# A change to a kernel

A Trainium2 kernel in raw Bass. Each change is traced through the code before it is run; then its result is given, and at the end why.

## The inputs

From the reference program:

~~~python
kernel_name = 'mk_vit_tower_d2_tok_img768_r4_d5325d'
~~~

The reference program's inputs, by name, type and shape:

~~~text
x: float32 [2, 32, 128, 128]
L0_tok_conv_w: float32 [128, 32, 8, 8]
L0_tok_conv_b: float32 [128]
L0_tok_ln1_g: float32 [2, 128]
L0_tok_ln1_b: float32 [2, 128]
L0_tok_qkv_w: float32 [2, 128, 1536]
L0_tok_out_w: float32 [2, 512, 128]
L0_tok_out_b: float32 [2, 128]
L0_tok_ln2_g: float32 [2, 128]
L0_tok_ln2_b: float32 [2, 128]
L0_tok_ff1_w: float32 [2, 128, 512]
L0_tok_ff1_b: float32 [2, 512]
L0_tok_ff2_w: float32 [2, 512, 128]
L0_tok_ff2_b: float32 [2, 128]
L0_tok_lnf_g: float32 [128]
L0_tok_lnf_b: float32 [128]
L0_tok_head_w: float32 [128, 192]
L0_tok_head_b: float32 [192]
L0_attn_w_in: float32 [768, 192]
L0_attn_w_conv: float32 [384, 1, 4]
L0_attn_b_conv: float32 [384]
L0_attn_w_xproj: float32 [44, 384]
L0_attn_w_dt: float32 [384, 12]
L0_attn_b_dt: float32 [384]
L0_attn_A_log: float32 [384, 16]
L0_attn_D_param: float32 [384]
L0_attn_w_out: float32 [192, 384]
L0_attn_w_norm: float32 [192]
L0_ffn_Wg: float32 [128, 192]
L0_ffn_e_bias: float32 [128]
L0_ffn_W_gate_up: float32 [128, 192, 928]
L0_ffn_W_down: float32 [128, 464, 192]
L0_ffn_Wsg: float32 [192, 928]
L0_ffn_Wsu: float32 [192, 928]
L0_ffn_Wsd: float32 [928, 192]
L1_attn_ln_gamma: float32 [192]
L1_attn_ln_beta: float32 [192]
L1_attn_wq: float32 [12, 64, 192]
L1_attn_wk: float32 [12, 64, 192]
L1_attn_xi: float32 [768, 192]
L1_ffn_switch_w: float32 [192, 8]
L1_ffn_switch_b: float32 [8]
L1_ffn_w1: float32 [8, 192, 768]
L1_ffn_b1: float32 [8, 768]
L1_ffn_w2: float32 [8, 768, 192]
L1_ffn_b2: float32 [8, 192]
~~~

## The kernel

This version passes the check below. Parts that the changes do not touch are left out, as marked.

~~~python
from contextlib import ExitStack
import numpy as np
import concourse.bass as bass
from concourse import mybir
from concourse.alu_op_type import AluOpType as ALU
fp32 = mybir.dt.float32
f32r = mybir.dt.float32r
u32 = mybir.dt.uint32
ACT = mybir.ActivationFunctionType
AX = mybir.AxisListType
P = 128
BATCH, SEQ = 2, 256
NT = BATCH * SEQ
T = NT // P
TB = SEQ // P
D = 192
DK, DC = 96, 2
EPS = 1e-5
BANK = 512
class Shared:
    def __init__(self, nc, ctx):
        self.nc = nc
        self.h = ctx.enter_context(nc.sbuf_tensor("h", [P, T, D], fp32))
        self.u = ctx.enter_context(nc.sbuf_tensor("u", [P, T, D], fp32))
        self.uT = ctx.enter_context(nc.sbuf_tensor("uT", [DK, DC, NT], fp32))
        self.ident = ctx.enter_context(nc.sbuf_tensor("ident", [P, P], fp32))
        self.ones = ctx.enter_context(nc.sbuf_tensor("ones", [P, P], fp32))
        self.neghalf = ctx.enter_context(nc.sbuf_tensor("neghalf", [P, T], fp32))
        self.stats = ctx.enter_context(nc.sbuf_tensor("stats", [P, T, 6], fp32))
        self.mv = ctx.enter_context(nc.sbuf_tensor("mv", [P, T, 2], fp32))
        self.var = ctx.enter_context(nc.sbuf_tensor("var", [P, T], fp32))
        self.rstd = ctx.enter_context(nc.sbuf_tensor("rstd", [P, T], fp32))
        self.ps = ctx.enter_context(nc.psum_tensor("ps", [P, 8, BANK], fp32))
        self.stage_semaphores = []
    def stage_semaphore(self, name):
        self.stage_semaphores.append(self.nc.alloc_semaphore(name))
        return self.stage_semaphores[-1]
    def end_stage(self):
        self.nc.clear_and_free_semaphores(self.stage_semaphores)
        self.stage_semaphores = []
        self.nc.all_engine_barrier()
def setup_stage(nc, s):
    consts_set = s.stage_semaphore("consts_set")
    with nc.Block() as block:
        @block.gpsimd
        def _(pool):
            pool.memset(s.ident[:, :], 0.0).then_inc(consts_set, 1)
            pool.memset(s.ones[:, :], 1.0).then_inc(consts_set, 1)
            pool.memset(s.neghalf[:, :], -0.5).then_inc(consts_set, 1)
            pool.wait_ge(consts_set, 3)
            pool.affine_select(out=s.ident[:, :], in_=s.ident[:, :], compare_op=ALU.not_equal,
                               fill=1.0, base=0, pattern=[[-1, P]], channel_multiplier=1)
def ln_vector(dve, s, y, x, n, var_ready, rstd_ready):
# ... lines 54 to 61 left out
    for t in range(T):
        last = dve.tensor_scalar(y[:, t, :], x[:, t, :], s.mv[:, t, 0:1], s.rstd[:, t:t + 1],
                                 ALU.subtract, ALU.mult)
    return last
def ln_pool(pool, s, n, var_ready, rstd_ready):
    pool.wait_ge(var_ready, n + 1)
    pool.tensor_tensor(s.rstd[:, :], s.var[:, :], s.neghalf[:, :], ALU.pow).then_inc(rstd_ready, 1)
def transpose_u(pe, s):
    for c in range(DC):
        for t in range(T):
            last = pe.transpose(s.ps[0:DK, c, t * P:(t + 1) * P], s.u[:, t, c * DK:(c + 1) * DK],
                                s.ident[:, :])
    return last
TD = 128
HEADS, DH = 8, 64
INNER = HEADS * DH
IC = INNER // P
KC = 2048 // P
FM = 512
FC = FM // P
LAYERS = 2
def tok_stage(nc, s, a):
    ctx = ExitStack()
    with ctx:
        def sb(name, shape):
            return ctx.enter_context(nc.sbuf_tensor(name, shape, fp32))
        def sem(name):
            return s.stage_semaphore(name)
# ... lines 90 to 117 left out
        ps = s.ps
# ... lines 119 to 151 left out
        with nc.Block() as block:
            @block.sync
            def _(sp):
                patch_v = a["patches"].rearrange("(k p) t -> p k t", p=P)
                conv_v = a["conv_w"].rearrange("(k p) d -> p k d", p=P)
                for g in range(4):
                    lot = slice(g * KC // 4, (g + 1) * KC // 4)
                    sp.dma_start(conv_w[:, lot, :], conv_v[:, lot, :]).then_inc(patch_in[g], 16)
                    sp.dma_start(patches[:, lot, :], patch_v[:, lot, :]).then_inc(patch_in[g], 16)
                sp.dma_start(conv_b[:, :], a["conv_b"]).then_inc(head_in, 16)
                sp.dma_start(lnf[:, :], a["tok_lnf"]).then_inc(head_in, 16)
# ... lines 163 to 173 left out
            def _(pool):
                pool.memset(ctxT[:, :, :, :], 0.0).then_inc(ctx_zeroed, 1)
                with pool.Fori(0, 2 * LAYERS + 1) as n:
                    ln_pool(pool, s, n, var_ready, rstd_ready)
# ... lines 178 to 190 left out
                def transpose_y(n):
                    pe.wait_ge(y_ready, n + 1)
                    for t in range(T):
                        last = pe.transpose(ps[:, 0, t * P:(t + 1) * P], y[:, t, :], s.ident[:, :])
                    last.then_inc(y_transposed, 1)
                    pe.wait_ge(yT_ready, n + 1)
# ... lines 197 to 266 left out
            def _(dve):
# ... lines 268 to 271 left out
                def normalise(n, gain, shift):
                    ln_vector(dve, s, y, x, n, var_ready, rstd_ready).then_inc(y_ready, 1)
                    dve.wait_ge(y_transposed, n + 1)
                    dve.tensor_scalar(yT[:, :], ps[:, 0, :], gain, shift, ALU.mult, ALU.add).then_inc(yT_ready, 1)
                with dve.Fori(0, LAYERS) as l:
# ... lines 277 to 282 left out
                    for t in range(T):
                        bank = ps[:, (5 + t) % 8, :].rearrange("p (h d) -> p h d", h=HEADS)
                        dve.wait_ge(q_scores, l * T + t + 1)
                        dve.reduce_max(qmax[:, t, :], bank, AX.X)
                        dve.drain()
                        dve.tensor_tensor(q[:, t, :].rearrange("p (h d) -> p h d", h=HEADS), bank,
                                          qmax[:, t, :].unsqueeze(2).broadcast_to((P, HEADS, DH)),
                                          ALU.subtract).then_inc(q_shifted, 1)
                    for t in range(T):
                        head = q[:, t, :].rearrange("p (h d) -> p h d", h=HEADS)
# ... lines 293 to 334 left out
            def _(act):
                with act.Fori(0, LAYERS) as l:
                    for c in range(IC):
                        act.wait_ge(k_max, l * IC + c + 1)
                        for b in range(BATCH):
                            last = act.activation(kT[:, c, b * SEQ:(b + 1) * SEQ], ps[:, 1 + c, b * SEQ:(b + 1) * SEQ],
                                                  ACT.Exp, bias=kneg[:, c, b:b + 1], accum_out=ksum[:, c, b:b + 1])
                        last.then_inc(k_exp, 1)
                    for t in range(T):
                        act.wait_ge(q_shifted, l * T + t + 1)
                        act.activation(q[:, t, :], q[:, t, :], ACT.Exp).then_inc(q_exp, 1)
                    for t in range(T):
                        act.wait_ge(v_product, l * T + t + 1)
                        act.copy(v[:, t, :], ps[:, 1 + t, :]).then_inc(v_ready, 1)
                    for m in range(FC):
                        act.wait_ge(hid_product, l * FC + m + 1)
                        act.activation(hidT[:, m, :], ps[:, 1 + m, :], ACT.Gelu, bias=cols[:, 4 + m:5 + m]).then_inc(hid_ready, 1)
DIN = 2 * D
MC = DIN // P
NS = 16
KW = 4
R = (D + 15) // 16
PAD = KW - 1
def mamba_stage(nc, s, a):
    ctx = ExitStack()
    with ctx:
        def sb(name, shape):
            return ctx.enter_context(nc.sbuf_tensor(name, shape, fp32))
        def sem(name):
            return s.stage_semaphore(name)
# ... lines 365 to 387 left out
        bc_dram = nc.dram_tensor("bc_rows", [2 * NS, NT], fp32).ap()
        ps = s.ps
# ... lines 390 to 416 left out
        with nc.Block() as block:
# ... lines 418 to 435 left out
            def _(pool):
                pool.memset(xp[:, :, :, 0:PAD], 0.0).then_inc(pad_zeroed, 1)
                for n in range(2):
                    ln_pool(pool, s, n, var_ready, rstd_ready)
            @block.tensor
            def _(pe):
# ... lines 442 to 450 left out
                pe.wait_ge(xc_ready, MC)
                for bank, lo, hi in ((0, 0, R), (1, R, R + 2 * NS)):
                    for c in range(MC):
                        last = pe.matmul(ps[0:hi - lo, bank, :], lhsT=w_x[:, c, lo:hi], rhs=xc[:, c, :],
                                         start=(c == 0), stop=(c == MC - 1))
                    last.then_inc(dbc_product, 1)
# ... lines 457 to 549 left out
            def _(act):
                act.wait_ge(weights_in, 7 * 16)
                for c in range(MC):
                    act.wait_ge(conv_done, c + 1)
                    act.activation(xc[:, c, :], xc[:, c, :], ACT.Silu, bias=cols[:, c, KW:KW + 1]).then_inc(xc_ready, 1)
                for c in range(MC):
                    act.wait_ge(x_product, MC + c + 1)
                    act.activation(z[:, c, :], ps[:, 5 + c, :], ACT.Silu).then_inc(xc_ready, 1)
                act.wait_ge(dbc_product, 1)
                act.copy(dt_in[:, :], ps[0:R, 0, :]).then_inc(dbc_ready, 1)
                act.wait_ge(dbc_product, 2)
                act.copy(bc[:, :], ps[0:2 * NS, 1, :]).then_inc(dbc_ready, 1)
                act.activation(a_log[:, :, :], a_log[:, :, :], ACT.Exp).then_inc(a_exp, 1)
                for c in range(MC):
# ... lines 564 to 566 left out
                for c in range(MC):
                    act.activation(soft[:, c, :], soft[:, c, :], ACT.Exp, scale=-1.0)
                act.drain()
                for c in range(MC):
                    act.activation(soft[:, c, :], soft[:, c, :], ACT.Ln, bias=1.0).then_inc(log_ready, 1)
                act.wait_ge(a_ready, 1)
                act.wait_ge(dt_ready, MC)
                with act.Fori(0, NS // 2) as i:
                    for k in range(2):
                        n = i * 2 + k
                        act.wait_ge(decay_free, n + 1)
                        for c in range(MC):
                            act.activation(decay[:, k, c, :], dt[:, c, :], ACT.Exp,
                                           scale=a_log[:, c, bass.ds(n, 1)]).then_inc(decay_ready, 1)
NE = 128
TOP = 6
CAP = 192
SLOTS = 96
GROUPS = NE * CAP // SLOTS
SPARE = GROUPS
NI = 464
IK, IN_ = 116, 4
SI = 8
ROUTED_SCALE = 2.5
FAR = 100000.0
def moe_stage(nc, s, a):
    ctx = ExitStack()
    with ctx:
        def sb(name, shape, dt=fp32):
            return ctx.enter_context(nc.sbuf_tensor(name, shape, dt))
        def sem(name):
            return s.stage_semaphore(name)
# ... lines 599 to 608 left out
        before = sb("moe_before", [P, P])
# ... lines 610 to 641 left out
        tok_dram = nc.dram_tensor("tok_of_slot", [(GROUPS + 1) * SLOTS, 1], fp32).ap()
        u_dram = nc.dram_tensor("u_rows", [NT, D], fp32).ap()
        y_dram = nc.dram_tensor("y_of_slot", [(GROUPS + 1) * SLOTS, D], fp32).ap()
        ps = s.ps
# ... lines 646 to 672 left out
        with nc.Block() as block:
            @block.sync
            def _(sp):
# ... lines 676 to 684 left out
                for n in range(12):
                    lot = (GROUPS + 1) * SLOTS // 12
                    sp.dma_start(y_dram[n * lot:(n + 1) * lot, :].rearrange("r d -> (r d)").rearrange("(p n) -> p n", p=P),
                                 zeros[:, :]).then_inc(y_cleared, 16)
                sp.wait_ge(tok_scattered, TOP * T * 16)
# ... lines 690 to 764 left out
            def _(act):
                act.wait_ge(logits_ready, 1)
                act.activation(sig[:, :, :], ps[:, 2, :].rearrange("p (t e) -> p t e", t=T), ACT.Sigmoid).then_inc(sig_ready, 1)
                for j in range(SI):
                    act.wait_ge(s_product, j + 1)
                    if j >= 2:
                        act.wait_ge(s_ready, j - 1)
                    act.activation(s_act[:, j % 2, :], ps[0:IK, 2 * (j % 2), :], ACT.Silu).then_inc(s_silu, 1)
            @block.vector
            def _(dve):
# ... lines 775 to 823 left out
                dve.drain()
                dve.tensor_tensor(far_f[:, :, :], far_f[:, :, :], picked[:, :, 0, 0:T], ALU.subtract)
                dve.tensor_tensor(read_at[:, :, :], picked[:, :, 2, 0:T], slot_f[:, :, :], ALU.add)
                dve.scalar_tensor_tensor(out=weight[:, :, :], in0=weight[:, :, :], scalar=ROUTED_SCALE, in1=valid[:, :, :],
# ... lines 828 to 875 left out
        with nc.Block() as block:
            @block.sync
            def _(sp):
                with sp.Fori(0, sp.value_load(n_pairs[0:1, 0:1], min_val=1, max_val=GROUPS // 2)) as i:
                    for k in range(2):
                        e = sp.value_load(list_e[0:1, bass.ds(2 * i + k, 1)], min_val=0, max_val=NE - 1)
                        sp.wait_ge(gu_product[k], i + 1)
                        sp.dma_start(w_gu[k][:, :, :], a["moe_w_gu"][bass.ds(e, 1), :, :].rearrange("o (c p) f -> p (o c) f", p=DK)).then_inc(gu_in[k], 16)
                        sp.wait_ge(y_product[k], i + 1)
                        sp.dma_start(w_d[k][:, :, :], a["moe_w_d"][bass.ds(e, 1), :, :].rearrange("o (c p) f -> p (o c) f", p=IK)).then_inc(d_in[k], 16)
            @block.gpsimd
            def _(pool):
                with pool.Fori(0, pool.value_load(n_pairs[0:1, 0:1], min_val=1, max_val=GROUPS // 2)) as i:
                    for k in range(2):
                        g = pool.value_load(list_g[0:1, bass.ds(2 * i + k, 1)], min_val=0, max_val=GROUPS)
                        pool.wait_ge(rows_transposed[k], i + 1)
                        pool.tensor_copy(row_at[k][:, :], tok_at[:, bass.ds(g, 1)]).then_inc(row_at_set[k], 1)
                        pool.wait_ge(row_at_set[k], i + 1)
                        pool.sem_inc(gathers_begun, 1)
                        pool.indirect_dma_start(out=rows[k][:, :], out_offset=None, in_=u_dram,
                                                in_offset=bass.IndirectOffsetOnAxis(ap=row_at[k][:, 0:1], axis=0),
                                                bounds_check=NT - 1, oob_is_err=False).then_inc(rows_in[k], 16)
# ... lines 898 to 930 left out
            def _(act):
# ... lines 932 to 935 left out
                with act.Fori(0, n) as i:
# ... lines 937 to 941 left out
                    for k in range(2):
                        g = act.value_load(list_g[0:1, bass.ds(2 * i + k, 1)], min_val=0, max_val=GROUPS)
                        act.wait_ge(y_stored[k], i * 16 + 16)
                        act.wait_ge(y_product[k], i + 2)
                        act.copy(y[k][:, :], ps[0:SLOTS, 5 + k, 0:D]).then_inc(y_ready[k], 1)
                        act.wait_ge(y_ready[k], i + 2)
                        act.dma_start(y_dram.rearrange("(g c) d -> g c d", c=SLOTS)[bass.ds(g, 1), :, :].rearrange("o c d -> (o c) d"),
                                      y[k][:, :]).then_inc(y_stored[k], 16)
                for k in range(2):
                    act.wait_ge(y_stored[k], n * 16 + 16)
                    act.sem_inc(all_stored, 1)
            @block.vector
            def _(dve):
                for k in range(2):
                    dve.sem_inc(hid_ready[k], 1)
                with dve.Fori(0, dve.value_load(n_pairs[0:1, 0:1], min_val=1, max_val=GROUPS // 2)) as i:
                    for k in range(2):
                        dve.wait_ge(rows_transposed[k], i + 2)
                        dve.tensor_copy(rowsT[k][:, :, :], ps[0:DK, 7 * k, 0:DC * SLOTS].rearrange("p (c n) -> p c n", c=DC)).then_inc(rowsT_ready[k], 1)
                    for k in range(2):
                        dve.wait_ge(silu_ready[k], i + 1)
                        dve.tensor_tensor(hidT[k][:, :, :], act_g[k][:, :, :],
                                          ps[0:IK, 2 + 2 * k, 0:IN_ * SLOTS].rearrange("p (m n) -> p m n", m=IN_), ALU.mult).then_inc(hid_ready[k], 1)
        back = sb("moe_back", [P, TOP, T, D])
        acc = shared
        back_in = [sem(f"moe_back_in{k}") for k in range(TOP)]
        with nc.Block() as block:
            @block.gpsimd
            def _(pool):
                for k in range(TOP):
                    for t in range(T):
                        pool.indirect_dma_start(out=back[:, k, t, :], out_offset=None, in_=y_dram,
                                                in_offset=bass.IndirectOffsetOnAxis(ap=read_at[:, k, t:t + 1], axis=0),
                                                bounds_check=GROUPS * SLOTS - 1, oob_is_err=False).then_inc(back_in[k], 16)
            @block.vector
            def _(dve):
                for k in range(TOP):
                    dve.wait_ge(back_in[k], T * 16)
                    for t in range(T):
                        dve.scalar_tensor_tensor(out=acc[:, t, :], in0=back[:, k, t, :], scalar=weight[:, k, t:t + 1],
                                                 in1=acc[:, t, :], op0=ALU.mult, op1=ALU.add)
                    dve.drain()
                dve.tensor_copy(s.h[:, :, :], acc[:, :, :])
EH, EY = 12, 64
EC = EH * EY // P
EM = 768
DJ = 3
EMC = EM // P
STEPS = 12
ALPHA = 0.1
BETA = 0.125
PAIRS = EC * BATCH
SLOTS_W = PAIRS + 2
OUT_Q, OUT_K = 6, 7
Y_BANKS = (0, 1, 6)
ITEMS_OF = {-1: [("q", 0), ("k", 0), ("q", 1), ("k", 1), ("q_tok", 0), ("mem", 0)]}
for _s in range(SLOTS_W):
    _c = _s // 2
    ITEMS_OF[_s] = [("q_tok", _c + 1), ("k", _c + 2)] if _s % 2 else [("k_tok", _c), ("q", _c + 2)]
    ITEMS_OF[_s] = [_i for _i in ITEMS_OF[_s] if _i[1] < EC]
for _c, _s in ((1, 8), (2, 9), (3, 11), (4, PAIRS), (5, PAIRS)):
    ITEMS_OF[_s].append(("mem", _c))
ITEMS = [_i for _s in range(-1, SLOTS_W) for _i in ITEMS_OF[_s]]
NITEMS = len(ITEMS)
def energy_stage(nc, s, a):
    ctx = ExitStack()
    with ctx:
        def sb(name, shape, dt=fp32):
            return ctx.enter_context(nc.sbuf_tensor(name, shape, dt))
        def sem(name):
            return s.stage_semaphore(name)
        w_s = sb("en_w_s", [P, DJ, 3, EM], f32r)
        g_hi = sb("en_g_hi", [P, DJ, NT], f32r)
        g_lo = sb("en_g_lo", [P, 2, NT], f32r)
        g = sb("en_g", [P, 2, NT])
        wr = sb("en_wr", [P, 3, EMC, D])
        ln = sb("en_ln", [P, DJ, 2])
        x = s.u
        y = sb("en_y", [P, T, 2, D])
        q_c = sb("en_q", [P, 2, NT])
        k_c = sb("en_k", [P, 2, NT])
        q_s = sb("en_q_s", [P, 2, 2, NT], f32r)
        k_hi = sb("en_k_hi", [P, 2, 2, NT], f32r)
        k_lo = sb("en_k_lo", [P, 2, 2, NT], f32r)
        qn = sb("en_qn", [P, 3, T, P])
        kn = sb("en_kn", [P, 3, T, P])
        big = sb("en_big", [P, 3 * EC * NT])
        dqT, dkT, memT = (big[:, i * EC * NT:(i + 1) * EC * NT].rearrange("p (c n) -> p c n", c=EC) for i in range(3))
        wT = big[:, 0:DJ * 3 * EM].rearrange("p (j k e) -> p j k e", j=DJ, k=3)
        neg_max = sb("en_neg_max", [P, 6, TB])
        row_sum = sb("en_row_sum", [P, 6, TB])
        prob = [sb(f"en_prob{i}", [P, TB, SEQ]) for i in range(6)]
        probT = [sb(f"en_probT{i}", [P, TB, SEQ]) for i in range(4)]
        ps = s.ps
        HI = (slice(0, EY), slice(EY, P))
        LO = (slice(EY, P), slice(0, EY))
        weights_in = sem("en_weights_in")
        wr_in = sem("en_wr_in")
        k_lo_zeroed = sem("en_k_lo_zeroed")
        w_split = sem("en_w_split")
        var_ready, rstd_ready = sem("en_var_ready"), sem("en_rstd_ready")
        y_ready = sem("en_y_ready")
        y_transposed = sem("en_y_transposed")
        g_ready = sem("en_g_ready")
        g_hi_ready = sem("en_g_hi_ready")
        g_lo_ready = sem("en_g_lo_ready")
        item = sem("en_item")
        item_out = sem("en_item_out")
        q_hi_ready, k_hi_ready = sem("en_q_hi_ready"), sem("en_k_hi_ready")
        q_split, k_split = sem("en_q_split"), sem("en_k_split")
        scores = sem("en_scores")
        max_ready = sem("en_max_ready")
        exp_ready = sem("en_exp_ready")
        prob_ready = sem("en_prob_ready")
        transposed = sem("en_transposed")
        probT_ready = sem("en_probT_ready")
        pair_done = sem("en_pair_done")
        dq_ready, dk_ready = sem("en_dq_ready"), sem("en_dk_ready")
        grad_product = sem("en_grad_product")
        with nc.Block() as block:
            @block.sync
            def _(sp):
                for j, (lo, hi) in enumerate(((0, P), (EY, D))):
                    sp.dma_start(wT[:, 2 * j, :, :], a["en_wT"].rearrange("k p e -> p k e")[lo:hi, :, :]).then_inc(weights_in, 16)
                    sp.dma_start(ln[:, 2 * j, :], a["en_ln"][lo:hi, :]).then_inc(weights_in, 16)
                for at, (lo, hi) in ((slice(0, EY), (P, D)), (slice(EY, P), (0, EY))):
                    sp.dma_start(wT[at, 1, :, :], a["en_wT"].rearrange("k p e -> p k e")[lo:hi, :, :]).then_inc(weights_in, 16)
                    sp.dma_start(ln[at, 1, :], a["en_ln"][lo:hi, :]).then_inc(weights_in, 16)
                for k in range(3):
                    sp.dma_start(wr[:, k, :, :], a["en_w"][k].rearrange("(c p) d -> p c d", p=P)).then_inc(wr_in, 16)
            @block.gpsimd
            def _(pool):
                for r in range(2):
                    pool.memset(k_lo[LO[r], :, r, :].bitcast(fp32), 0.0).then_inc(k_lo_zeroed, 1)
                    pool.wait_ge(k_lo_zeroed, r + 1)
                def rstd(n):
                    for t in range(T):
                        pool.wait_ge(var_ready, n * T + t + 1)
                        pool.tensor_tensor(s.rstd[:, t:t + 1], s.var[:, t:t + 1], s.neghalf[:, 0:1], ALU.pow).then_inc(rstd_ready, 1)
                        pool.wait_ge(rstd_ready, n * T + t + 1)
                rstd(0)
                rstd(1)
                with pool.Fori(0, STEPS) as n:
                    for c in range(1, EC):
                        pool.wait_ge(q_hi_ready, n * EC + c + 1)
                        for r in range(2):
                            pool.tensor_tensor(q_s[LO[r], c % 2, r, :], q_c[HI[r], c % 2, :],
                                               q_s[HI[r], c % 2, r, :].bitcast(fp32), ALU.subtract).then_inc(q_split, 1)
                            pool.wait_ge(q_split, 2 * EC * n + 2 * c + r + 1)
                        pool.wait_ge(k_hi_ready, n * EC + c + 1)
                        for r in range(2):
                            pool.tensor_tensor(k_lo[HI[r], c % 2, r, :], k_c[HI[r], c % 2, :],
                                               k_hi[HI[r], c % 2, r, :].bitcast(fp32), ALU.subtract).then_inc(k_split, 1)
                            pool.wait_ge(k_split, 2 * EC * n + 2 * c + r + 1)
                    rstd(n + 2)
            @block.tensor
            def _(pe):
                pe.wait_ge(w_split, 1)
                pe.wait_ge(k_lo_zeroed, 2)
                pe.wait_ge(wr_in, 3 * 16)
                with pe.Fori(0, STEPS) as n:
                    for t in range(T):
                        pe.wait_ge(y_ready, n * T + t + 1)
                        for j in range(DJ):
                            last = pe.transpose(ps[:, Y_BANKS[j], t * P:(t + 1) * P],
                                                y[:, t, :, :].rearrange("p k d -> p (k d)")[:, j * P:(j + 1) * P], s.ident[:, :])
                    last.then_inc(y_transposed, 1)
                    pe.wait_ge(g_hi_ready, n * DJ + DJ)
                    pe.wait_ge(g_lo_ready, n + 1)
                    def make(p):
                        kind, c = ITEMS[p]
                        if p >= 2:
                            pe.wait_ge(item_out, n * NITEMS + p - 1)
                        bank = ps[:, p % 2, :]
                        if kind in ("q_tok", "k_tok"):
                            of = ITEMS.index((kind[0], c))
                            if of > p - 2:
                                pe.wait_ge(item_out, n * NITEMS + of + 1)
                            src = (q_c if kind == "q_tok" else k_c)[:, c % 2, :]
                            for t in range(T):
                                last = pe.transpose(bank[:, t * P:(t + 1) * P], src[:, t * P:(t + 1) * P], s.ident[:, :])
                        else:
                            lot = ("q", "k", "mem").index(kind)
                            terms = ((0, g_hi[:, 0, :]), (0, g_lo[:, 0, :]), (1, g_hi[:, 1, :]), (1, g_lo[:, 1, :]), (2, g_hi[:, 2, :]))
                            for i, (j, part) in enumerate(terms):
                                last = pe.matmul(bank, lhsT=w_s[:, j, lot, c * P:(c + 1) * P], rhs=part,
                                                 start=(i == 0), stop=(i == len(terms) - 1))
                        last.then_inc(item, 1)
                    def score(w, r):
                        c, b = w // BATCH, w % BATCH
                        if b == 0 and r == 0:
                            pe.wait_ge(q_split, 2 * EC * n + 2 * c + 2)
                            pe.wait_ge(k_split, 2 * EC * n + 2 * c + 2)
                        if w > 0:
                            pe.wait_ge(exp_ready, n * 2 * PAIRS + 2 * w + r - 1)
                        for i in range(TB):
                            lo = b * SEQ + i * P
                            for part in (k_hi, k_lo):
                                last = pe.matmul(ps[:, 2 + r, i * SEQ:(i + 1) * SEQ], lhsT=q_s[:, c % 2, r, lo:lo + P],
                                                 rhs=part[:, c % 2, r, b * SEQ:(b + 1) * SEQ], start=(part is k_hi), stop=(part is k_lo))
                        last.then_inc(scores, 1)
                    def transpose(w, r):
                        if w > 0:
                            pe.wait_ge(probT_ready, n * 2 * PAIRS + 2 * w + r - 1)
                        pe.wait_ge(prob_ready, n * 2 * PAIRS + 2 * w + r + 1)
                        for i in range(TB):
                            for j in range(TB):
                                last = pe.transpose(ps[:, 4 + r, j * SEQ + i * P:j * SEQ + (i + 1) * P],
                                                    prob[(2 * w + r) % 6][:, i, j * P:(j + 1) * P], s.ident[:, :])
                        last.then_inc(transposed, 1)
                    def combine(w):
                        c, b = w // BATCH, w % BATCH
                        if b == 0:
                            pe.wait_ge(item_out, n * NITEMS + ITEMS.index(("k_tok", c)) + 1)
                            if c >= 1:
                                pe.wait_ge(dq_ready, n * EC + c)
                                pe.wait_ge(dk_ready, n * EC + c)
                        seq = slice(b * SEQ, (b + 1) * SEQ)
                        for i in range(TB):
                            for r in range(2):
                                pe.matmul(ps[HI[r], OUT_K, seq], lhsT=qn[:, c % 3, b * TB + i, HI[r]],
                                          rhs=prob[(2 * w + r) % 6][:, i, :], start=(i == 0), stop=(i == TB - 1))
                        pe.wait_ge(probT_ready, n * 2 * PAIRS + 2 * w + 2)
                        for j in range(TB):
                            for r in range(2):
                                last = pe.matmul(ps[HI[r], OUT_Q, seq], lhsT=kn[:, c % 3, b * TB + j, HI[r]],
                                                 rhs=probT[(2 * w + r) % 4][:, j, :], start=(j == 0), stop=(j == TB - 1))
                        last.then_inc(pair_done, 1)
                    def back(t, lot, src, c, start=False, stop=False):
                        return pe.matmul(ps[:, 2 + t, 0:D], lhsT=src[:, c, t * P:(t + 1) * P], rhs=wr[:, lot, c, :],
                                         start=start, stop=stop)
                    def back_mem(t):
                        if t == 0:
                            pe.wait_ge(item_out, n * NITEMS + NITEMS)
                        if t < 2:
                            pe.wait_ge(exp_ready, n * 2 * PAIRS + 2 * PAIRS - 1 + t)
                        else:
                            pe.wait_ge(probT_ready, n * 2 * PAIRS + 2 * PAIRS - 3 + t)
                        for c in range(EMC):
                            back(t, 2, memT, c, start=(c == 0))
                    p = 0
                    for _ in ITEMS_OF[-1]:
                        make(p)
                        p += 1
                    for slot in range(SLOTS_W):
                        if slot < PAIRS:
                            score(slot, 0)
                            score(slot, 1)
                        for _ in ITEMS_OF[slot][:1]:
                            make(p)
                            p += 1
                        if 1 <= slot <= PAIRS:
                            transpose(slot - 1, 0)
                            transpose(slot - 1, 1)
                        for _ in ITEMS_OF[slot][1:]:
                            make(p)
                            p += 1
                        if slot == PAIRS + 1:
                            back_mem(0)
                        if slot >= 2:
                            combine(slot - 2)
                    for t in range(1, T):
                        back_mem(t)
                    for t in range(T):
                        for c in range(EC):
                            pe.wait_ge(dq_ready, n * EC + c + 1)
                            back(t, 0, dqT, c)
                            pe.wait_ge(dk_ready, n * EC + c + 1)
                            last = back(t, 1, dkT, c, stop=(c == EC - 1))
                        last.then_inc(grad_product, 1)
            @block.scalar
            def _(act):
                act.wait_ge(weights_in, 8 * 16)
                with act.Fori(0, STEPS) as n:
                    act.wait_ge(y_transposed, n + 1)
                    act.activation(g_hi[:, 2, :], ps[:, Y_BANKS[2], :], ACT.Identity, bias=ln[:, 2, 1:2], scale=ln[:, 2, 0:1]).then_inc(g_hi_ready, 1)
                    for j in range(2):
                        act.wait_ge(g_ready, n * 2 + j + 1)
                        act.copy(g_hi[:, j, :], g[:, j, :]).then_inc(g_hi_ready, 1)
                    def take(p):
                        kind, c = ITEMS[p]
                        act.wait_ge(item, n * NITEMS + p + 1)
                        bank = ps[:, p % 2, :]
                        if kind in ("q", "k"):
                            if c >= 2:
                                act.wait_ge(q_split if kind == "q" else k_split, 2 * EC * n + 2 * c - 2)
                            last = act.copy((q_c if kind == "q" else k_c)[:, c % 2, :], bank)
                        elif kind == "mem":
                            last = act.activation(memT[:, c, :], bank, ACT.Relu)
                        else:
                            if c >= 3:
                                act.wait_ge(pair_done, n * PAIRS + BATCH * (c - 2))
                            last = act.copy((qn if kind == "q_tok" else kn)[:, c % 3, :, :], bank.rearrange("p (t n) -> p t n", t=T))
                        last.then_inc(item_out, 1)
                    def exponentiate(w, r):
                        u = (2 * w + r) % 6
                        act.wait_ge(max_ready, n * 2 * PAIRS + 2 * w + r + 1)
                        if w >= 3:
                            act.wait_ge(pair_done, n * PAIRS + w - 2)
                        for i in range(TB):
                            last = act.activation(prob[u][:, i, :], ps[:, 2 + r, i * SEQ:(i + 1) * SEQ], ACT.Exp,
                                                  bias=neg_max[:, u, i:i + 1], accum_out=row_sum[:, u, i:i + 1])
                        last.then_inc(exp_ready, 1)
                    p = 0
                    for _ in ITEMS_OF[-1]:
                        take(p)
                        p += 1
                    for slot in range(SLOTS_W):
                        if slot >= 4 and slot % 2 == 0:
                            c = slot // 2 - 2
                            act.wait_ge(pair_done, n * PAIRS + 2 * c + 2)
                            act.mul(dqT[:, c, :], ps[:, OUT_Q, :], 1.0 / BETA).then_inc(dq_ready, 1)
                        if slot < PAIRS:
                            exponentiate(slot, 0)
                            exponentiate(slot, 1)
                        for _ in ITEMS_OF[slot][:1]:
                            take(p)
                            p += 1
                        if 1 <= slot <= PAIRS:
                            w = slot - 1
                            for r in range(2):
                                act.wait_ge(transposed, n * 2 * PAIRS + 2 * w + r + 1)
                                if w >= 2:
                                    act.wait_ge(pair_done, n * PAIRS + w - 1)
                                act.copy(probT[(2 * w + r) % 4][:, :, :], ps[:, 4 + r, :].rearrange("p (j n) -> p j n", j=TB)).then_inc(probT_ready, 1)
                        for _ in ITEMS_OF[slot][1:]:
                            take(p)
                            p += 1
                    act.wait_ge(pair_done, n * PAIRS + PAIRS)
                    act.mul(dqT[:, EC - 1, :], ps[:, OUT_Q, :], 1.0 / BETA).then_inc(dq_ready, 1)
            @block.vector
            def _(dve):
                def normalised(y, x, t, n):
                    dve.bn_stats(s.stats[:, t, :], x)
                    dve.drain()
                    dve.bn_aggr(s.mv[:, t, :], s.stats[:, t, :])
                    dve.drain()
                    dve.tensor_scalar(s.var[:, t:t + 1], s.mv[:, t, 1:2], EPS, None, ALU.add).then_inc(var_ready, 1)
                    dve.wait_ge(rstd_ready, n * T + t + 1)
                    if len(y.shape) == 3:
                        x = x.unsqueeze(1).broadcast_to((P, 2, D))
                    return dve.tensor_scalar(y, x, s.mv[:, t, 0:1], s.rstd[:, t:t + 1], ALU.subtract, ALU.mult)
                for t in range(T):
                    normalised(x[:, t, :], s.h[:, t, :], t, 0)
                dve.drain()
                for t in range(T):
                    normalised(y[:, t, :, :], x[:, t, :], t, 1).then_inc(y_ready, 1)
                dve.wait_ge(weights_in, 8 * 16)
                dve.tensor_scalar(wT[:, :, 1, :], wT[:, :, 1, :], BETA, None, ALU.mult)
                dve.drain()
                dve.tensor_copy(w_s[:, :, :, :], wT)
                dve.drain()
                dve.tensor_tensor(w_s[EY:P, 1, :, :], wT[EY:P, 1, :, :], w_s[EY:P, 1, :, :].bitcast(fp32), ALU.subtract)
                dve.tensor_tensor(w_s[:, 2, :, :], wT[:, 2, :, :], w_s[:, 2, :, :].bitcast(fp32), ALU.subtract).then_inc(w_split, 1)
                with dve.Fori(0, STEPS) as n:
                    dve.wait_ge(y_transposed, n + 1)
                    for j in range(2):
                        dve.tensor_scalar(g[:, j, :], ps[:, Y_BANKS[j], :], ln[:, j, 0:1], ln[:, j, 1:2], ALU.mult, ALU.add).then_inc(g_ready, 1)
                    for j in range(2):
                        dve.wait_ge(g_hi_ready, n * DJ + 2 + j)
                        last = dve.tensor_tensor(g_lo[:, j, :], g[:, j, :], g_hi[:, j, :].bitcast(fp32), ALU.subtract)
                    last.then_inc(g_lo_ready, 1)
                    def split_q(c):
                        dve.wait_ge(item_out, n * NITEMS + ITEMS.index(("q", c)) + 1)
                        for r in range(2):
                            last = dve.tensor_copy(q_s[HI[r], c % 2, r, :], q_c[HI[r], c % 2, :])
                        last.then_inc(q_hi_ready, 1)
                        if c == 0:
                            dve.drain()
                            for r in range(2):
                                dve.tensor_tensor(q_s[LO[r], 0, r, :], q_c[HI[r], 0, :],
                                                  q_s[HI[r], 0, r, :].bitcast(fp32), ALU.subtract).then_inc(q_split, 1)
                    def split_k(c):
                        dve.wait_ge(item_out, n * NITEMS + ITEMS.index(("k", c)) + 1)
                        for r in range(2):
                            for at in (HI[r], LO[r]):
                                last = dve.tensor_copy(k_hi[at, c % 2, r, :], k_c[HI[r], c % 2, :])
                        last.then_inc(k_hi_ready, 1)
                        if c == 0:
                            dve.drain()
                            for r in range(2):
                                dve.tensor_tensor(k_lo[HI[r], 0, r, :], k_c[HI[r], 0, :],
                                                  k_hi[HI[r], 0, r, :].bitcast(fp32), ALU.subtract).then_inc(k_split, 1)
                    split_q(0)
                    split_k(0)
                    split_q(1)
                    for slot in range(SLOTS_W):
                        w = slot
                        if slot >= 4 and slot % 2 == 0:
                            c = slot // 2 - 2
                            dve.wait_ge(pair_done, n * PAIRS + 2 * c + 2)
                            dve.tensor_copy(dkT[:, c, :], ps[:, OUT_K, :]).then_inc(dk_ready, 1)
                        if slot < PAIRS:
                            for r in range(2):
                                dve.wait_ge(scores, n * 2 * PAIRS + 2 * w + r + 1)
                                dve.tensor_reduce(neg_max[:, (2 * w + r) % 6, :], ps[:, 2 + r, :].rearrange("p (i m) -> p i m", i=TB),
                                                  axis=AX.X, op=ALU.max, negate=True).then_inc(max_ready, 1)
                            c = slot // 2 + 1 + slot % 2
                            if c < EC:
                                (split_k, split_q)[slot % 2](c)
                            for r in range(2):
                                u = (2 * w + r) % 6
                                dve.wait_ge(exp_ready, n * 2 * PAIRS + 2 * w + r + 1)
                                dve.reciprocal(row_sum[:, u, :], row_sum[:, u, :])
                                dve.drain()
                                for i in range(TB):
                                    last = dve.tensor_scalar(prob[u][:, i, :], prob[u][:, i, :], row_sum[:, u, i:i + 1], None, ALU.mult)
                                last.then_inc(prob_ready, 1)
# ... lines 1350 to 1358 left out
SE = 8
SCAP = 5 * NT // (4 * SE)
SF = 768
SM = SF // P
def switch_stage(nc, s, a):
    ctx = ExitStack()
    with ctx:
        def sb(name, shape, dt=fp32):
            return ctx.enter_context(nc.sbuf_tensor(name, shape, dt))
        def sem(name):
            return s.stage_semaphore(name)
# ... lines 1370 to 1396 left out
        ps = s.ps
# ... lines 1398 to 1420 left out
        with nc.Block() as block:
            @block.sync
            def _(sp):
                sp.dma_start(w_switch[:, :, :], a["sw_w_switch"].rearrange("(c p) e -> p c e", p=DK)).then_inc(small_in, 16)
                sp.dma_start(b_switch[:, :], a["sw_b_switch"]).then_inc(small_in, 16)
                with sp.Fori(0, SE // 2) as i:
                    for k in range(2):
                        e = bass.ds(2 * i + k, 1)
                        sp.wait_ge(down_product[k], i + 1)
                        sp.dma_start(w1[k][:, :, :], a["sw_w1"][e, :, :].rearrange("o (c p) f -> p (o c) f", p=DK)).then_inc(w_in[k], 16)
                        sp.dma_start(b1[k][:, :], a["sw_b1"][e, :, :].rearrange("o p m -> p (o m)")).then_inc(w_in[k], 16)
                        sp.dma_start(w2[k][:, :, :], a["sw_w2"][e, :, :].rearrange("o (c p) d -> p (o c) d", p=P)).then_inc(w_in[k], 16)
                        sp.dma_start(b2[k][:, :], a["sw_b2"][e, :]).then_inc(w_in[k], 16)
            @block.gpsimd
            def _(pool):
                pool.iota(iota_j[:, :], [[1, slots]], base=0, channel_multiplier=0, allow_small_or_imprecise_dtypes=True).then_inc(consts, 1)
                pool.iota(tok_id[:, :], [[P, T]], base=0, channel_multiplier=1, allow_small_or_imprecise_dtypes=True).then_inc(consts, 1)
                ln_pool(pool, s, 0, var_ready, rstd_ready)
            @block.tensor
            def _(pe):
# ... lines 1441 to 1452 left out
                pe.wait_ge(routed, 1)
                for bank, src in ((3, p_max), (4, route)):
                    for t in range(T):
                        last = pe.matmul(ps[:, bank, t * P:(t + 1) * P], lhsT=src[:, t:t + 1].broadcast_to((P, P)),
                                         rhs=s.ident[:, :], start=True, stop=True)
                last.then_inc(spread, 1)
# ... lines 1459 to 1497 left out
            def _(act):
# ... lines 1499 to 1502 left out
                for e in range(SE):
                    act.wait_ge(select_transposed, e + 1)
                    act.copy(selectT[:, e, :], ps[0:SCAP, 4 + e % 4, :]).then_inc(selectT_ready, 1)
                with act.Fori(0, SE // 2) as i:
                    for k in range(2):
# ... lines 1508 to 1511 left out
            def _(dve):
# ... lines 1513 to 1521 left out
                dve.drain()
                dve.tensor_tensor(prob[:, :, :], logits, row_max[:, :].unsqueeze(2).broadcast_to((P, T, SE)), ALU.subtract).then_inc(shifted, 1)
                dve.wait_ge(exp_ready, 1)
                dve.reduce_sum(row_max[:, :], prob[:, :, :], AX.X)
# ... lines 1526 to 1585 left out
def laid_out(i):
    g = {k: np.asarray(v) for k, v in i.items()}
    put = {}
    def add(name, a):
        put[name] = np.ascontiguousarray(a)
# ... lines 1591 to 1626 left out
    add("sw_b2", g["L1_ffn_b2"])
    return put
def vit_tower(nc, a):
    with ExitStack() as ctx:
# ... lines 1631 to 1643 left out
        h_stored = s.stage_semaphore("h_stored")
        with nc.Block() as block:
            @block.sync
            def _(sp):
                sp.dma_start(a["out"].rearrange("(t p) d -> p t d", p=P), s.h[:, :, :]).then_inc(h_stored, 16)
                sp.wait_ge(h_stored, 16)
def kernel(**inputs):
    import concourse.bacc as bacc
    from concourse.bass_utils import run_bass_kernel_spmd
    nc = bacc.Bacc("TRN2", target_bir_lowering=False, num_devices=1)
    put = laid_out(inputs)
    a = {name: nc.dram_tensor("in_" + name, v.shape, mybir.dt.from_np(v.dtype), kind="ExternalInput").ap()
         for name, v in put.items()}
    a["out"] = nc.dram_tensor("out_h", (NT, D), fp32, kind="ExternalOutput").ap()
    vit_tower(nc, a)
    r = run_bass_kernel_spmd(nc, [{"in_" + name: v for name, v in put.items()}], core_ids=[0])
    return r.results[0]["out_h"].reshape(BATCH, SEQ, D)
~~~

## The check

Each version is built for the chip and then run in the instruction-level simulator with its race detector on. The run must end, and the outputs must be finite and agree with the reference within bounds. A version can fail by a data race, a semaphore race, a deadlock, NaN or inf, wrong values, a read of memory that it has not written, or a refusal by the build. The simulator fills memory that was never written with NaN and refuses most reads of bytes that still belong to an earlier tile.

## Change 1, to the kernel above

~~~diff
--- before.py
+++ after.py
@@ -993,7 +993,7 @@
 PAIRS = EC * BATCH
 SLOTS_W = PAIRS + 2
 OUT_Q, OUT_K = 6, 7
-Y_BANKS = (0, 1, 6)
+Y_BANKS = (6, 7, 2)
 ITEMS_OF = {-1: [("q", 0), ("k", 0), ("q", 1), ("k", 1), ("q_tok", 0), ("mem", 0)]}
 for _s in range(SLOTS_W):
     _c = _s // 2
@@ -1042,7 +1042,6 @@
         var_ready, rstd_ready = sem("en_var_ready"), sem("en_rstd_ready")
         y_ready = sem("en_y_ready")
         y_transposed = sem("en_y_transposed")
-        g_ready = sem("en_g_ready")
         g_hi_ready = sem("en_g_hi_ready")
         g_lo_ready = sem("en_g_lo_ready")
         item = sem("en_item")
@@ -1106,8 +1105,20 @@
                             last = pe.transpose(ps[:, Y_BANKS[j], t * P:(t + 1) * P],
                                                 y[:, t, :, :].rearrange("p k d -> p (k d)")[:, j * P:(j + 1) * P], s.ident[:, :])
                     last.then_inc(y_transposed, 1)
-                    pe.wait_ge(g_hi_ready, n * DJ + DJ)
-                    pe.wait_ge(g_lo_ready, n + 1)
+                    def product(p, terms):
+                        kind, c = ITEMS[p]
+                        for j, part in terms:
+                            if p == 0 and part is g_hi:
+                                pe.wait_ge(g_hi_ready, n * DJ + j + 1)
+                            if p == 0 and part is g_lo and j == 1:
+                                pe.wait_ge(g_lo_ready, n * 2 + 1)
+                            if p == 0 and part is g_lo and j == 0:
+                                pe.wait_ge(g_lo_ready, n * 2 + 2)
+                            last = pe.matmul(ps[:, p % 2, :], lhsT=w_s[:, j, ("q", "k", "mem").index(kind), c * P:(c + 1) * P],
+                                             rhs=part[:, j, :], start=(part is g_hi and j == 0), stop=(part is g_lo and j == 0))
+                        return last
+                    hi_terms = tuple((j, g_hi) for j in range(DJ))
+                    lo_terms = ((1, g_lo), (0, g_lo))
                     def make(p):
                         kind, c = ITEMS[p]
                         if p >= 2:
@@ -1121,11 +1132,7 @@
                             for t in range(T):
                                 last = pe.transpose(bank[:, t * P:(t + 1) * P], src[:, t * P:(t + 1) * P], s.ident[:, :])
                         else:
-                            lot = ("q", "k", "mem").index(kind)
-                            terms = ((0, g_hi[:, 0, :]), (0, g_lo[:, 0, :]), (1, g_hi[:, 1, :]), (1, g_lo[:, 1, :]), (2, g_hi[:, 2, :]))
-                            for i, (j, part) in enumerate(terms):
-                                last = pe.matmul(bank, lhsT=w_s[:, j, lot, c * P:(c + 1) * P], rhs=part,
-                                                 start=(i == 0), stop=(i == len(terms) - 1))
+                            last = product(p, hi_terms + lo_terms)
                         last.then_inc(item, 1)
                     def score(w, r):
                         c, b = w // BATCH, w % BATCH
@@ -1179,8 +1186,13 @@
                             pe.wait_ge(probT_ready, n * 2 * PAIRS + 2 * PAIRS - 3 + t)
                         for c in range(EMC):
                             back(t, 2, memT, c, start=(c == 0))
-                    p = 0
-                    for _ in ITEMS_OF[-1]:
+                    for terms in (hi_terms, lo_terms):
+                        for p in range(2):
+                            last = product(p, terms)
+                            if terms is lo_terms:
+                                last.then_inc(item, 1)
+                    p = 2
+                    for _ in ITEMS_OF[-1][2:]:
                         make(p)
                         p += 1
                     for slot in range(SLOTS_W):
@@ -1214,10 +1226,8 @@
                 act.wait_ge(weights_in, 8 * 16)
                 with act.Fori(0, STEPS) as n:
                     act.wait_ge(y_transposed, n + 1)
-                    act.activation(g_hi[:, 2, :], ps[:, Y_BANKS[2], :], ACT.Identity, bias=ln[:, 2, 1:2], scale=ln[:, 2, 0:1]).then_inc(g_hi_ready, 1)
-                    for j in range(2):
-                        act.wait_ge(g_ready, n * 2 + j + 1)
-                        act.copy(g_hi[:, j, :], g[:, j, :]).then_inc(g_hi_ready, 1)
+                    for j in range(DJ):
+                        act.activation(g_hi[:, j, :], ps[:, Y_BANKS[j], :], ACT.Identity, bias=ln[:, j, 1:2], scale=ln[:, j, 0:1]).then_inc(g_hi_ready, 1)
                     def take(p):
                         kind, c = ITEMS[p]
                         act.wait_ge(item, n * NITEMS + p + 1)
@@ -1295,12 +1305,13 @@
                 dve.tensor_tensor(w_s[:, 2, :, :], wT[:, 2, :, :], w_s[:, 2, :, :].bitcast(fp32), ALU.subtract).then_inc(w_split, 1)
                 with dve.Fori(0, STEPS) as n:
                     dve.wait_ge(y_transposed, n + 1)
-                    for j in range(2):
-                        dve.tensor_scalar(g[:, j, :], ps[:, Y_BANKS[j], :], ln[:, j, 0:1], ln[:, j, 1:2], ALU.mult, ALU.add).then_inc(g_ready, 1)
-                    for j in range(2):
-                        dve.wait_ge(g_hi_ready, n * DJ + 2 + j)
-                        last = dve.tensor_tensor(g_lo[:, j, :], g[:, j, :], g_hi[:, j, :].bitcast(fp32), ALU.subtract)
-                    last.then_inc(g_lo_ready, 1)
+                    for j in (1, 0):
+                        dve.tensor_scalar(g[:, j, :], ps[:, Y_BANKS[j], :], ln[:, j, 0:1], ln[:, j, 1:2], ALU.mult, ALU.add)
+                    dve.wait_ge(g_hi_ready, n * DJ + 2)
+                    for j in (1, 0):
+                        if j == 0:
+                            dve.drain()
+                        dve.tensor_tensor(g_lo[:, j, :], g[:, j, :], g_hi[:, j, :].bitcast(fp32), ALU.subtract).then_inc(g_lo_ready, 1)
                     def split_q(c):
                         dve.wait_ge(item_out, n * NITEMS + ITEMS.index(("q", c)) + 1)
                         for r in range(2):
~~~

### Trace

1. The hunks, in order.
 - `Y_BANKS` goes from `(0, 1, 6)` to `(6, 7, 2)`: the PSUM banks that receive the transposed y.
 - The semaphore `g_ready` is removed.
 - On the tensor queue, two waits (`g_hi_ready`, `g_lo_ready`) go. `product` is added with its own waits at p == 0, and the terms are reordered into `hi_terms` and `lo_terms`.
 - `make` calls `product` for matmul items.
 - Items 0 and 1 are emitted interleaved in banks 0 and 1, and the loop starts from p = 2.
 - On the scalar queue, all three `g_hi` chunks now come directly from PSUM by `ACT.Identity`.
 - On the vector queue, `g` is formed in order (1, 0) without an increment. One wait on `g_hi_ready` follows, then two subtractions with a drain between them, and `g_lo_ready` rises twice per trip.

2. Bank reuse for the transposes. Do banks 6 and 7 still hold unread data at trip n? Their earlier readers are `dqT` (bank 6) and `dkT` (bank 7). The last passes of `back` wait on `dq_ready` and `dk_ready` at n*EC + EC, so both reads end before the next trip's transposes. Bank 2 holds gradient t=0. Its reader is among the left-out vector lines, and the next transposes wait on `y_ready`; the gradient update presumably precedes that increment, but those lines are not printed. For trip 0 nothing is pending.

3. After the transposes, bank 2 is next written by `score(0, 0)`. Product p=0 waits `g_hi_ready >= n*DJ + 3` for j=2, which is the scalar read of bank 2, so that write is ordered. Banks 6 and 7 are next written by `combine(0)`. That call comes after waits reaching through `q_split`, `k_split` and `prob_ready`, all of which follow the vector reads on the vector queue. Closed.

4. Banks 0 and 1 for items 0 and 1. `product` has no `item_out` wait for them, so could the previous trip's last items be unread? `back_mem(0)` waits `item_out >= n*NITEMS + NITEMS`, so all items of the trip are taken before the trip ends. The order of `ITEMS[0:2]` is ("q", 0), ("k", 0), and both are matmul items. Each bank has one open group: start at (g_hi, 0), stop at (g_lo, 0). Two open groups in different banks do not clear each other's bits. `item` rises once for p=0 and once for p=1, then `make(2)` waits `item_out >= n*NITEMS + 1`. The counts match.

5. Semaphore counts. `g_hi_ready` rises 3 per trip in order j=0,1,2, and the waits are 3n+1, 3n+2, 3n+3. `g_lo_ready` rises 2 per trip, j=1 first; the waits 2n+1 for j=1 and 2n+2 for j=0 agree. At n=0 the values are 1 and 2, at n=5 they are 11 and 12, and at n=11 they are 23 and 24. Later items need no waits, since p=0 has passed them all. The removed `g_ready` has no remaining user in the printed lines. No cycle: ACT waits only on `y_transposed`, DVE on that and ACT.

6. Overwriting `g_hi` and `g_lo` in the next trip. Both engines first wait `y_transposed >= n+1`, a tensor instruction after all item matmuls of the previous trip, and matmuls complete in program order. Closed.

7. Values. The same five terms are summed in another order. `g_hi` now rounds the ACT result while `g` is the DVE result. `g_lo = g - g_hi` absorbs their difference, so hi plus lo still represents g. The Identity form with column bias and scale was already used for j=2. Nothing changes in value beyond rounding.

8. The vector sequence at a trip is:
 - V1: `tensor_scalar(g[:, 1, :])`, no increment
 - V2: `tensor_scalar(g[:, 0, :])`, no increment
 - wait `g_hi_ready >= 3n+2`
 - V3: `tensor_tensor(g_lo[:, 1, :], g[:, 1, :], ...)`
 - drain
 - V4: `tensor_tensor(g_lo[:, 0, :], g[:, 0, :], ...)`

 What orders V1's write of `g[:, 1, :]` before V3's read? Before the change, the increments of `g_ready` were awaited by ACT, whose `act.copy` raised `g_hi_ready`, on which DVE waited; that chain covered the write. Now `g_hi_ready` comes from ACT reading PSUM after `y_transposed` alone. At n=0, ACT can raise it to 2 without any regard to V1, so the wait carries no ordering on `g`.

9. Does queue order suffice for V1 to V3? The Trainium skill (VectorE: DVE Perf Modes) says the pipeline flush after an op does not make a same-engine read-after-write safe without a semaphore. It also reports that one intervening DVE op removed the staleness in measurement, and V2 intervenes here. So on silicon stale data is unlikely. A race detector, however, asks for a semaphore or drain. The kernel itself drains at such distances: in the back stage `acc[:, t, :]` is rewritten T=4 instructions later, and a `dve.drain()` closes each k. The drain in the new code stands between V3 and V4, so it covers V2's write for V4 only. V1 to V3 is left with neither drain nor semaphore.

10. The PSUM readers. ACT reads bank 6 (j=0), then bank 7 (j=1), then bank 2; DVE reads bank 7 (j=1), then bank 6 (j=0). Both start at `y_transposed >= n+1`. Is there an order between ACT on bank 7 and DVE on bank 7? V1 makes no increment and ACT waits on none, so no. Likewise bank 6 has ACT j=0 against V2. The crossed order keeps them apart only if both engines' first reads end together. For 512 fp32 elements ACT streams at 1.2 GHz and DVE at 0.96 GHz, so ACT may reach bank 7 while V1 still reads it. The Trainium skill (PSUM — Partial Sum Buffer) counts reads against reads in the same bank and quadrant as a collision. Before, ACT read only bank 6 and DVE only 0 and 1, so this overlap is new.

11. Weighing. Addresses, counts, accumulation groups and liveness hold. These unordered pairs remain: V1's write against V3's read of `g[:, 1, :]`, present on every trip from n=0, and the scalar and vector reads of banks 6 and 7. The PSUM reads come first in time, and the missing drain is independent of schedule. Both are the same class of failure. The forecast is a data race in the first trip; the remaining doubt is whether the detector accepts one intervening vector instruction and read-read sharing of a bank.

Verdict before the run: it fails with a data race (chance of passing: 17 in 100).

### Result

The version failed with a data race.

~~~text
PsumBankConflict: PSUM bank conflict (core 0): Activation READ(ps) and the earlier DVE READ(ps) both use PSUM bank 6, partitions 0-31, and nothing orders them: the earlier instruction is DVE instruction #655 and engine Activation is only synchronized with DVE instructions through #653.
Prior Instruction I-3556 : DVE TensorScalarPtr out=[dt.float32@en_g_set:[[1024, 128], [1, 512]]] in=[dt.float32@ps_set+3072:[[4096, 128], [1, 512]], dt.float32@en_ln_set:[[6, 128], [1, 1]], dt.float32@en_ln_set+1:[[6, 128], [1, 1]]] op0=AluOpType.mult reverse0=False op1=AluOpType.add reverse1=False apply_transpose=False is_tensor_scalar_addr=False is_scalar_tensor_tensor=False is_tensor_tensor_scan=False negate_second_output=False 
Current Instruction I-3094 : ACT Activation wait:S[en_y_transposed]>=R[Activation_tmp_3091] out=[dt.float32r@en_g_hi_set:[[1536, 128], [1, 512]]] in=[dt.float32@ps_set+3072:[[4096, 128], [1, 512]], dt.float32@en_ln_set+1:[[6, 128], [1, 1]], dt.float32@en_ln_set:[[6, 128], [1, 1]], 0] func=ActivationFunctionType.Identity  update:S[en_g_hi_ready]++1
~~~

## Trying a fix

Step 10 found it: offset 3072 is bank 6, where DVE #655, V2, and the Activation read at j=0 are unordered; bank 7 has the same gap. The repair tried here orders both pairs. Routing V1 through ACT's bank 7 read also closes step 9's `g[:, 1, :]` gap.

~~~diff
--- before.py
+++ after.py
@@ -1043,4 +1043,5 @@
         y_ready = sem("en_y_ready")
         y_transposed = sem("en_y_transposed")
+        g_ready = sem("en_g_ready")
         g_hi_ready = sem("en_g_hi_ready")
         g_lo_ready = sem("en_g_lo_ready")
@@ -1228,4 +1229,6 @@
                     act.wait_ge(y_transposed, n + 1)
                     for j in range(DJ):
+                        if j == 1:
+                            act.wait_ge(g_ready, n + 1)
                         act.activation(g_hi[:, j, :], ps[:, Y_BANKS[j], :], ACT.Identity, bias=ln[:, j, 1:2], scale=ln[:, j, 0:1]).then_inc(g_hi_ready, 1)
                     def take(p):
@@ -1307,5 +1310,9 @@
                     dve.wait_ge(y_transposed, n + 1)
                     for j in (1, 0):
-                        dve.tensor_scalar(g[:, j, :], ps[:, Y_BANKS[j], :], ln[:, j, 0:1], ln[:, j, 1:2], ALU.mult, ALU.add)
+                        if j == 0:
+                            dve.wait_ge(g_hi_ready, n * DJ + 1)
+                        last = dve.tensor_scalar(g[:, j, :], ps[:, Y_BANKS[j], :], ln[:, j, 0:1], ln[:, j, 1:2], ALU.mult, ALU.add)
+                        if j == 1:
+                            last.then_inc(g_ready, 1)
                     dve.wait_ge(g_hi_ready, n * DJ + 2)
                     for j in (1, 0):
~~~

ACT's bank 6 read now precedes V2, and V1's bank 7 read precedes ACT's. The first reads wait on neither new edge, so no cycle forms. V1's increment also reaches V3 through ACT's second `g_hi_ready` increment, while the existing drain covers V2 to V4. One `g_ready` increment per trip matches n + 1. The remaining risk is bank 2, whose gradient reader is not printed; it likely precedes `y_ready`, so a pass is expected. Chance of passing: 88 in 100.

The patched version passed the check.

The run confirms that the patched version builds and passes every part of the check; it was not run on a chip. The patch cures the fault: each read of banks 6 and 7 now has a place in an order between the engines. It brings back `g_ready` with one increment per trip and gives up the freedom of ACT j=1 and V2 to run ahead of the other engine. The forecast's remark on bank 2's reader was a guess at left-out lines.

## Why change 1 failed

The deciding rule, in the message, is that accesses by two engines to one PSUM bank and quadrant must be ordered, read against read included; the Trainium skill's PSUM page says that two engines must not access one bank and quadrant at once, reads against reads included. Before the change, disjoint banks protected these reads: ACT read bank 6 and DVE banks 0 and 1. That page reports errors and wrong data, so on a chip overlapping reads could return wrong data; the overlap itself was not run.

The trace in hindsight. Step 10 decided it, and the result settles the part of step 11's doubt that concerns read-read sharing of a bank.

Step 9's "asks for a semaphore or drain" stays untested: the first run stopped at the bank conflict, and in the patched version the pair V1 to V3 is ordered through `g_ready` and ACT's j=1 increment, so no run shows how the detector judges it alone.

Step 2's remark on bank 2 rests on left-out lines; the patched version passed with bank 2 in `Y_BANKS`.

To carry over. When a change brings a second engine to a PSUM bank, list every pair of accesses by different engines to one bank and quadrant, reads against reads included, and name what orders each pair, since crossed loop orders do not. When an intermediate handoff is removed, also check what else its semaphore ordered.
